# A change to a kernel

A Trainium2 kernel in raw Bass. Each change is traced through the code before it is run; then its result is given, and at the end why.

## The inputs

From the reference program:

~~~python
kernel_name = 'mk_xattn_ffn_d1_seqx_r8_fc46c3'
~~~

The reference program's inputs, by name, type and shape:

~~~text
x: float32 [32, 56, 512]
ctx_4096: float32 [32, 1500, 512]
L0_xattn_Wq: float32 [1536, 512]
L0_xattn_Wk: float32 [384, 512]
L0_xattn_Wv: float32 [384, 512]
L0_xattn_Wo: float32 [512, 1536]
L0_ffn_W_gate: float32 [512, 8]
L0_ffn_b_gate: float32 [8]
L0_ffn_W_e: float32 [8, 512, 512]
L0_ffn_b_e: float32 [8, 512]
~~~

## The kernel

This version passes the check below. Parts that the changes do not touch are left out, as marked.

~~~python
from contextlib import ExitStack
import concourse.bass as bass
from concourse import mybir
F32 = mybir.dt.float32
F32R = mybir.dt.float32r
U32 = mybir.dt.uint32
ALU = mybir.AluOpType
ACT = mybir.ActivationFunctionType
AX = mybir.AxisListType
P = 128
B, Q, D = 32, 56, 512
S = 1500
H, KV, HD = 16, 4, 96
G = H // KV
E = 8
EPS = 1e-5
SCALE = float(HD) ** -0.5
KT = D // P
# ... lines 19 to 24 left out
KTILES = KD // P
# ... lines 26 to 33 left out
NVT = S // VT
GROUPS = 4
# ... lines 36 to 46 left out
PARTS = 2 * HALVES
UNITS = 7
NU = KV * UNITS
SBANKS = 4
AHEAD = 3
# ... lines 52 to 54 left out
OT = ROWS // P
HT = HH // P
HEAD_PIECES = [(0, 0, 96, 0), (0, 96, 32, 1), (1, 0, 64, 1), (1, 64, 64, 2), (2, 0, 32, 2), (2, 32, 96, 3)]
TERMS = ((0, 0), (0, 1), (1, 0))
def wait_apart(eng, sem, value, waited):
    eng.wait_ge(sem, value)
    eng.sem_inc(waited, 1)
def f(ap):
    return ap.bitcast(F32)
def load_ctx(sp, stream, io, b, n, first=False):
# ... lines 65 to 75 left out
    hi, lo = (p[:, c, k:k + KH] for p in stream["parts"])
    pool.tensor_tensor(lo, stream["raw"][:, n % RAW], f(hi), ALU.subtract).then_inc(stream["lo"], 1)
def project(nc, w, stream, io, scratch):
    with ExitStack() as ctx:
        sb = lambda name, shape, dt=F32: ctx.enter_context(nc.sbuf_tensor(name, shape, dt))
        sem = lambda name: ctx.enter_context(nc.semaphore(name))
        w_raw = sb("w_raw", [P, 2, KT, KD])
        wq = [sb(f"wq_{n}", [P, KT, HH], F32R) for n in ("hi", "lo")]
        x = sb("x_group", [RT, GT, D])
        xn = sb("x_normed", [RT, GT, D])
        stats = sb("ln_stats", [RT, GT, 6])
        mv = sb("ln_mean_var", [RT, GT, 2])
        std = sb("ln_std", [RT, GT])
        rstd = sb("ln_rstd", [RT, GT])
        eps = sb("eps_p", [P, 1])
        ident = sb("ident_p", [P, P])
        xt = [sb(f"xt_{n}", [P, KT, GR], F32R) for n in ("hi", "lo")]
        out = [sb(f"proj_out_{n}", [P, OSLOTS, GR], F32R) for n in ("hi", "lo")]
        pt = [ctx.enter_context(nc.psum_tensor(f"ps_xt{i}", [P, GR], F32)) for i in range(KT)]
        po = [ctx.enter_context(nc.psum_tensor(f"ps_out{i}", [P, GR], F32)) for i in range(OBANKS)]
        waited = sem("waited_p")
        x_loaded = sem("x_loaded")
        w_loaded = [sem(f"w_loaded{i}") for i in range(2)]
        consts = sem("consts_ready")
        stats_done, mv_done, std_done, rstd_done = sem("stats_done"), sem("mv_done"), sem("std_done"), sem("rstd_done")
        normed = sem("normed")
        turned = sem("turned")
        xt_hi, xt_lo = sem("xt_hi_ready"), sem("xt_lo_ready")
        w_hi, w_lo = sem("w_hi_ready"), sem("w_lo_ready")
        out_done = sem("out_done")
        out_hi, out_lo = sem("out_hi_ready"), sem("out_lo_ready")
        stored = [sem(f"stored{i}") for i in range(OSLOTS)]
        xg = io["x"].rearrange("(g t r) d -> g r t d", t=GT, r=RT)
        qk_d = [s.rearrange("m (g c) -> g m c", c=GR) for s in scratch["qk"]]
        v_d = [s.rearrange("(g t r) n -> g t r n", t=GT, r=RT) for s in scratch["v"]]
        cols = lambda i: slice(i * KD, (i + 1) * KD)
        w_from = [io["wq"][:, :, cols(i)] for i in range(WQP)] + [io["wk"], io["wv"]]
        w_to = [[t[:, :, cols(i)] for t in wq] for i in range(WQP)] + [[t[:] for t in w[n]] for n in ("wk", "wv")]
        def uses(i):
            return len(range(i, NOUT, OSLOTS))
        with nc.Block() as block:
# ... lines 117 to 127 stand in the diff
                    for n in range(NOUT):
                        if not more and n < 3 * LOADS and n % 3 == 0:
                            load_ctx(sp, stream, io, 0, n // 3, first=True)
                        sp.wait_ge(out_lo, g * NOUT + n + 1)
                        for i in range(2):
                            if n < MK:
                                src, dst = f(out[i][:, n % OSLOTS, :]), qk_d[i][g, n * P:(n + 1) * P]
# ... lines 135 to 141 stand in the diff
                    sp.wait_ge(stored[i], 32 * GROUPS * uses(i))
            @block.gpsimd
            def _(pool):
                pool.memset(eps[:], EPS).then_inc(consts, 1)
                pool.memset(ident[:], 0.0).then_inc(consts, 1)
                pool.wait_ge(consts, 2)
                pool.affine_select(out=ident[:], in_=ident[:], compare_op=ALU.not_equal, fill=1.0, base=0,
                                   pattern=[[-1, P]], channel_multiplier=1).then_inc(consts, 1)
# ... lines 150 to 152 left out
            def _(act):
# ... lines 154 to 156 left out
                def split_out(g, n):
                    act.wait_ge(out_done, g * NOUT + n + 1)
                    act.wait_ge(stored[n % OSLOTS], g * (32 * uses(n % OSLOTS)) + 32 * (n // OSLOTS))
                    R, N = (P, GR) if n < MK else (RT, KD)
                    act.copy(out[0][0:R, n % OSLOTS, 0:N], po[n % OBANKS][0:R, 0:N]).then_inc(out_hi, 1)
                def turn(g):
                    for k in range(KT):
                        act.wait_ge(turned, g * KT + k + 1)
                        if k == 0:
                            act.wait_ge(out_done, g * NOUT)
                        act.copy(xt[0][:, k, :], pt[k][:]).then_inc(xt_hi, 1)
                def split_w(i):
                    act.wait_ge(w_loaded[i % 2], 16 * (i // 2) + 16)
                    act.copy(w_to[i][0], w_raw[:, i % 2]).then_inc(w_hi, 1)
                split_w(0)
# ... lines 172 to 189 stand in the diff
            def _(dve):
                def moments(g):
                    dve.wait_ge(x_loaded, g * 16 + 16)
                    for t in range(GT):
                        dve.bn_stats(stats[:, t, :], x[:, t, :]).then_inc(stats_done, 1)
                    for t in range(GT):
                        wait_apart(dve, stats_done, g * GT + t + 1, waited)
                        dve.bn_aggr(mv[:, t, :], stats[:, t, :]).then_inc(mv_done, 1)
                def norm(g):
                    dve.wait_ge(std_done, g + 1)
                    dve.wait_ge(turned, g * KT)
                    dve.reciprocal(rstd[:], std[:]).then_inc(rstd_done, 1)
                    dve.wait_ge(rstd_done, g + 1)
                    for t in range(GT):
                        dve.tensor_scalar(xn[:, t, :], x[:, t, :], mv[:, t, 0:1], rstd[:, t:t + 1],
                                          ALU.subtract, ALU.mult).then_inc(normed, 1)
                def split_out(g, n):
                    dve.wait_ge(out_hi, g * NOUT + n + 1)
                    R, N = (P, GR) if n < MK else (RT, KD)
                    dve.tensor_tensor(out[1][0:R, n % OSLOTS, 0:N], po[n % OBANKS][0:R, 0:N],
                                      f(out[0][0:R, n % OSLOTS, 0:N]), ALU.subtract).then_inc(out_lo, 1)
                def turn(g):
                    for k in range(KT):
                        dve.wait_ge(xt_hi, g * KT + k + 1)
                        dve.tensor_tensor(xt[1][:, k, :], pt[k][:], f(xt[0][:, k, :]), ALU.subtract).then_inc(xt_lo, 1)
                def split_w(i):
                    dve.wait_ge(w_hi, i + 1)
                    dve.tensor_tensor(w_to[i][1], w_raw[:, i % 2], f(w_to[i][0]), ALU.subtract).then_inc(w_lo, 1)
                moments(0)
# ... lines 219 to 236 stand in the diff
            def _(pe):
                pe.wait_ge(consts, 3)
                def turn(g):
                    pe.wait_ge(normed, g * GT + GT)
                    pe.wait_ge(xt_lo, g * KT)
                    for k in range(KT):
                        for t in range(GT):
                            mm = pe.transpose(pt[k][:, t * RT:(t + 1) * RT], xn[:, t, k * P:(k + 1) * P], ident[0:RT, 0:RT])
                        mm.then_inc(turned, 1)
                def product(g, n):
                    pe.wait_ge(out_lo, g * NOUT + max(n - OBANKS + 1, 0))
                    last = 3 * KT - 1
                    for j in range(3 * KT):
# ... lines 250 to 252 left out
                        if n < MK:
                            stat = wq[a][:, k, n * P:(n + 1) * P] if n < MQ else w["wk"][a][:, k, (n - MQ) * P:(n - MQ + 1) * P]
                            mm = pe.matmul(po[n % OBANKS][:, :], stat, xt[b][:, k, :], start=(j == 0), stop=(j == last))
                        else:
                            t = n - MK
                            mm = pe.matmul(po[n % OBANKS][0:RT, 0:KD], xt[a][:, k, t * RT:(t + 1) * RT], w["wv"][b][:, k, :],
                                           start=(j == 0), stop=(j == last))
                    mm.then_inc(out_done, 1)
                def group(g, more):
                    for n in range(NOUT):
                        if n % KTILES == 0 and n <= MK:
                            pe.wait_ge(w_lo, n // KTILES + 1)
                        product(g, n)
                        if n == NOUT - 4 and more:
                            turn(g + 1)
# ... lines 268 to 271 left out
def attend(nc, w, stream, io, scratch):
    with ExitStack() as ctx:
        sb = lambda name, shape, dt=F32: ctx.enter_context(nc.sbuf_tensor(name, shape, dt))
        sem = lambda name: ctx.enter_context(nc.semaphore(name))
        ct = stream["parts"]
        kt = [sb("keys_hi", [HD, KV, SL], F32R), sb("keys_lo", [HD + 1, KV, SL], F32R)]
        vt_hi = sb("values_hi", [VT, NVT + 1, KV, HD + 1], F32R)
# ... lines 279 to 281 left out
        prs = [sb(f"probs_{n}", [VT, PRING, 2 * GQ], F32R) for n in ("hi", "lo")]
# ... lines 283 to 286 left out
        ones = sb("ones_a", [HALF, P], F32R)
# ... lines 288 to 294 left out
        consts = sem("consts_ready_a")
# ... lines 296 to 302 left out
        stored = [sem(f"att_stored{i}") for i in range(2)]
# ... lines 304 to 307 left out
        with nc.Block() as block:
            @block.sync
            def _(sp):
# ... lines 311 to 331 left out
                with sp.Fori(0, B - 1) as b:
# ... lines 333 to 337 left out
                    sp.wait_ge(pv_done, b * NU + NU)
                    load_v(b + 1)
                store(B - 1)
                for i in range(2):
                    sp.wait_ge(stored[i], B * KV // 2 * 32)
            @block.gpsimd
            def _(pool):
                pool.memset(negident[:], 0.0).then_inc(cleared, 1)
# ... lines 346 to 351 stand in the diff
            @block.scalar
            def _(act):
                def keys(b, c, i):
                    s = slice(c * CS, (c + 1) * CS)
                    n = c * KTILES + i
                    act.wait_ge(proj_done, b * NPROJ + n + 1)
                    act.copy(kt[0][0:HD, i, s], pproj[n % 2][0:HD, 0:CS]).then_inc(proj_hi, 1)
                    act.copy(kt[0][i * PIECE:(i + 1) * PIECE, KTILES, s], pproj[n % 2][HD:P, 0:CS]).then_inc(proj_hi, 1)
# ... lines 360 to 363 left out
                def exp(b, u):
                    j = u % UNITS
                    R, N = (VT, 2 * GQ) if j < UNITS - 1 else (Q, GQ)
                    act.wait_ge(scores_done, b * NU + u + 1)
                    act.wait_ge(p_lo, b * NU + max(u - PRING + 1, 0))
                    act.activation(pr[0:R, u % PRING, 0:N], psc[0:R, u % SBANKS, 0:N], ACT.Exp, scale=SCALE).then_inc(exp_done, 1)
                def probs_hi(b, u):
                    j = u % UNITS
                    R, N = (VT, 2 * GQ) if j < UNITS - 1 else (Q, GQ)
                    act.wait_ge(exp_done, b * NU + u + 1)
                    act.wait_ge(pv_done, b * NU + max(u - PRING + 1, 0))
                    act.copy(prs[0][0:R, u % PRING, 0:N], pr[0:R, u % PRING, 0:N]).then_inc(p_hi, 1)
# ... lines 376 to 379 left out
                def batch(b, more):
                    for c in range(CHUNKS):
                        for i in range(KTILES):
                            keys(b, c, i)
                    for t in range(NVT):
                        values(b, t)
                        if more and t in (4, 8):
                            act.wait_ge(proj_done, b * NPROJ + CHUNKS * KTILES + t)
# ... lines 388 to 400 stand in the diff
                            take_out(b, (u - 9) // UNITS)
                    take_out(b, KV - 1)
                with act.Fori(0, B - 1) as b:
                    batch(b, True)
# ... lines 405 to 414 stand in the diff
                    dve.wait_ge(proj_hi, b * NHI + 2 * n + 1)
                    dve.tensor_tensor(kt[1][0:HD, i, s], pproj[n % 2][0:HD, 0:CS], f(kt[0][0:HD, i, s]), ALU.subtract)
                    piece = slice(i * PIECE, (i + 1) * PIECE)
                    dve.wait_ge(proj_hi, b * NHI + 2 * n + 2)
                    dve.tensor_tensor(kt[1][piece, KTILES, s], pproj[n % 2][HD:P, 0:CS], f(kt[0][piece, KTILES, s]),
                                      ALU.subtract).then_inc(proj_lo, 1)
                def values(b, t):
                    n = CHUNKS * KTILES + t
                    dve.wait_ge(proj_hi, b * NHI + NHI - NVT + t + 1)
                    dve.tensor_tensor(vt_lo[:, t], pproj[n % 2][0:VT, 0:KD].rearrange("p (h d) -> p h d", d=HD),
                                      f(vt_hi[:, t, :, 0:HD]), ALU.subtract).then_inc(proj_lo, 1)
                def part_max(b, p):
                    dve.wait_ge(maxmm_done, b * PARTS + p + 1)
                    N = MAXCOLS[p % 2][1]
# ... lines 429 to 434 stand in the diff
                    for i in range(2):
                        shape = [HALF, KV, HALF]
                        dve.tensor_tensor(mdiag[:, i, :].rearrange("p (a b) -> p a b", a=KV),
                                          negident[:].unsqueeze(1).broadcast_to(shape),
                                          mrow[:, i * KV:(i + 1) * KV].unsqueeze(2).broadcast_to(shape),
                                          ALU.mult).then_inc(mdiag_done, 1)
                def probs_lo(b, u):
                    j = u % UNITS
                    R, N = (VT, 2 * GQ) if j < UNITS - 1 else (Q, GQ)
                    dve.wait_ge(p_hi, b * NU + u + 1)
                    dve.tensor_tensor(prs[1][0:R, u % PRING, 0:N], pr[0:R, u % PRING, 0:N], f(prs[0][0:R, u % PRING, 0:N]),
                                      ALU.subtract).then_inc(p_lo, 1)
                with dve.Fori(0, B) as b:
                    for c in range(CHUNKS):
# ... lines 449 to 465 stand in the diff
                        pe.wait_ge(ctx_lo, b * LOADS + (c + 1) * HALVES_C)
                    pe.wait_ge(proj_lo, b * NPROJ + max(n - 1, 0))
                    for j in range(3 * KT):
                        a, v = TERMS[j % 3]
                        mm = pe.matmul(pproj[n % 2][:, 0:CS], w["wk"][a][:, j // 3, i * P:(i + 1) * P], ct[v][:, c, j // 3, :],
                                       start=(j == 0), stop=(j == 3 * KT - 1))
                    mm.then_inc(proj_done, 1)
                def project_values(b, t, part):
# ... lines 474 to 478 left out
                    for j in range(part * half, part * half + half):
                        a, v = TERMS[j % 3]
                        mm = pe.matmul(pproj[n % 2][0:VT, 0:KD], ct[a][:, t // VTC, j // 3, s], w["wv"][v][:, j // 3, :],
# ... lines 482 to 501 left out
                def scores(b, u):
                    h, j = u // UNITS, u % UNITS
                    if u < SBANKS:
                        pe.wait_ge(max_done, b * PARTS + PARTS)
                    else:
                        pe.wait_ge(exp_done, b * NU + u - SBANKS + 1)
                    tiles = (2 * j, 2 * j + 1) if j < UNITS - 1 else (NVT,)
                    for n, t in enumerate(tiles):
                        s = slice(t * VT, min((t + 1) * VT, SL))
                        R = s.stop - s.start
                        o = psc[0:R, u % SBANKS, n * GQ:(n + 1) * GQ]
                        c = slice(h * GQ, (h + 1) * GQ)
                        pe.matmul(o, kt[0][:, h, s], q[0][0:HD, c], start=True, stop=False)
                        pe.matmul(o, kt[0][:, h, s], q[1][:, c], start=False, stop=False)
                        if u == 0 and n == 0:
                            pe.wait_ge(mneg_done, b + 1)
                        mm = pe.matmul(o, kt[1][:, h, s], q[0][:, c], start=False, stop=True)
                    mm.then_inc(scores_done, 1)
                def weigh(b, u):
# ... lines 521 to 529 left out
                    for n, t in enumerate(tiles):
                        R = VT if t < NVT else Q
                        c = slice(n * GQ, (n + 1) * GQ)
                        o = pav[0:HD + 1, h % 2, 0:GQ]
                        hi, lo = (x[0:R, u % PRING, c] for x in prs)
                        pe.matmul(o, vt_hi[0:R, t, h], hi, start=(t == 0), stop=False)
                        pe.matmul(pav[0:HD, h % 2, 0:GQ], vt_lo[0:R, t, h], hi, start=False, stop=False)
                        mm = pe.matmul(o, vt_hi[0:R, t, h], lo, start=False, stop=(t == NVT))
                    mm.then_inc(pv_done, 1)
                with pe.Fori(0, B) as b:
                    for c in range(CHUNKS):
                        for i in range(KTILES):
                            project_keys(b, c, i)
                    for t in range(NVT):
                        for part in range(2):
# ... lines 545 to 553 stand in the diff
                            scores(b, u + AHEAD)
                        weigh(b, u)
def combine(nc, io, scratch):
    with ExitStack() as ctx:
        sb = lambda name, shape, dt=F32: ctx.enter_context(nc.sbuf_tensor(name, shape, dt))
        sem = lambda name: ctx.enter_context(nc.semaphore(name))
        wo_raw = sb("wo_raw", [P, HT, D])
        wo = [sb(f"wo_{n}", [P, HT, D], F32R) for n in ("hi", "lo")]
        wg = sb("w_gate", [P, KT, E])
        bg = sb("b_gate", [1, E])
        ones = sb("ones_g", [1, P])
        ident = sb("ident_g", [P, P])
        iota_u = sb("iota_u", [P, E], mybir.dt.int32)
        iota = sb("iota_f", [P, E])
        eps = sb("eps_g", [P, 1])
# ... lines 569 to 575 stand in the diff
        xn = sb("xn_g", [P, D])
        xt = sb("xt_g", [P, 2, KT, P])
# ... lines 578 to 601 stand in the diff
            def _(sp):
                def load(t, s):
                    cols = bass.ds(t * P, P)
                    sp.dma_start(att[:, s], att_v[:, :, cols]).then_inc(loaded[s], 16)
                    sp.dma_start(x[:, s], x_v[t]).then_inc(loaded[s], 16)
                    for k, p0, n, h in HEAD_PIECES:
                        src = scratch["rz"][:, cols].rearrange("(a h) r -> h a r", h=4)[h:h + 1]
# ... lines 609 to 627 stand in the diff
                        sp.wait_ge(x1_done, t + 1)
                        load(t + 2, s)
                    store(t, s)
                with sp.Fori(0, OT // 2 - 1) as i:
                    for s in range(2):
                        tile(2 * i + s, s, True)
                for s in range(2):
                    tile(OT - 2 + s, s, False)
                for s in range(2):
                    sp.wait_ge(stored[s], 32 * OT // 2)
            @block.gpsimd
            def _(pool):
                pool.memset(eps[:], EPS).then_inc(consts, 1)
                pool.memset(ones[:], 1.0).then_inc(consts, 1)
                pool.memset(ident[:], 0.0).then_inc(consts, 1)
                pool.iota(iota_u[:], pattern=[[1, E]], base=0, channel_multiplier=0).then_inc(consts, 1)
                pool.wait_ge(consts, 4)
# ... lines 645 to 739 stand in the diff
        sem = lambda name: ctx.enter_context(nc.semaphore(name))
        BANKS, YRING = 4, 2
        we_raw = sb("we_raw", [P, 2, KT, D])
        we = [sb(f"we_{n}", [P, E, KT, D], F32R) for n in ("hi", "lo")]
        be_raw = sb("be_raw", [E, D])
        be_lo = sb("be_lo", [E, D], F32R)
        be = sb("be", [2 * E, D], F32R)
        pick_f = sb("pick_f", [2 * E, E, P])
        pick = sb("pick", [2 * E, E, P], F32R)
        xt = sb("xt_e", [P, 2, KT, P])
        xs = [sb(f"xs_{n}", [P, 2, KT, P], F32R) for n in ("hi", "lo")]
        x1 = sb("x1_e", [P, 2, D + E])
        y = sb("y", [P, YRING, D])
        acc = sb("acc", [P, 2, D])
        po = [ctx.enter_context(nc.psum_tensor(f"ps_e{i}", [P, D], F32)) for i in range(BANKS)]
        w_loaded = [sem(f"we_loaded{i}") for i in range(2)]
        b_loaded, b_moved = sem("be_loaded"), sem("be_moved")
        loaded = [sem(f"tile_loaded{i}") for i in range(2)]
        consts = sem("consts_e")
        w_hi, w_lo, b_hi, b_lo = sem("we_hi_ready"), sem("we_lo_ready"), sem("be_hi_ready"), sem("be_lo_ready")
        x_hi, x_lo = sem("xs_hi_ready"), sem("xs_lo_ready")
        e_done, relu_done, acc_done = sem("expert_done"), sem("relu_done"), sem("acc_done")
        stored = [sem(f"out_stored{i}") for i in range(2)]
        out_v = out_d.rearrange("(t r) d -> t r d", r=P)
        with nc.Block() as block:
# ... lines 765 to 779 left out
                def tile(t, s, more):
                    sp.wait_ge(acc_done, t * E + E)
                    if more:
                        load(t + 2, s)
                    sp.dma_start(out_v[t], acc[:, s]).then_inc(stored[s], 16)
# ... lines 785 to 792 left out
            def _(pool):
                pool.memset(pick_f[:], 0.0).then_inc(consts, 1)
                for n in range(2):
                    pool.wait_ge(consts, n + 1)
                    pool.affine_select(out=pick_f[:], in_=pick_f[:], compare_op=ALU.not_equal, fill=1.0, base=-E * n,
                                       pattern=[[-1, E], [0, P]], channel_multiplier=1).then_inc(consts, 1)
            @block.scalar
            def _(act):
# ... lines 801 to 821 stand in the diff
                    tile(OT // 2 - 1, s, s == 0)
            @block.vector
            def _(dve):
                def split(t, s):
                    dve.wait_ge(x_hi, t + 1)
                    dve.tensor_tensor(xs[1][:, s], xt[:, s], f(xs[0][:, s]), ALU.subtract).then_inc(x_lo, 1)
                split(0, 0)
                dve.wait_ge(b_hi, 1)
# ... lines 830 to 848 stand in the diff
                    tile(OT // 2 - 1, s, s == 0)
# ... lines 850 to 856 stand in the diff
                        pe.wait_ge(x_lo, t + 1)
                        for e in range(E):
                            pe.wait_ge(w_lo, e + 1)
                            pe.wait_ge(relu_done, t * E + max(e - BANKS + 1, 0))
# ... lines 861 to 866 stand in the diff
        "qk": [nc.dram_tensor(f"qk_{n}", (HH + KD, ROWS), F32, kind="Internal").ap() for n in ("hi", "lo")],
        "v": [nc.dram_tensor(f"v_{n}", (ROWS, KD), F32, kind="Internal").ap() for n in ("hi", "lo")],
        "att": nc.dram_tensor("att_t", (HH, ROWS), F32, kind="Internal").ap(),
        "z": nc.dram_tensor("sums", (H, ROWS), F32, kind="Internal").ap(),
        "rz": nc.dram_tensor("inverse_sums", (H, ROWS), F32, kind="Internal").ap(),
        "x1": nc.dram_tensor("x1_gate", (OT, P, D + E), F32, kind="Internal").ap(),
        "xt": nc.dram_tensor("xt_normed", (OT, P, KT * P), F32, kind="Internal").ap(),
    }
    scratch["xt"] = scratch["xt"].rearrange("t p (k r) -> t p k r", k=KT)
    with ExitStack() as ctx:
        w = {name: [ctx.enter_context(nc.sbuf_tensor(f"{name}_{n}", [P, KT, KD], F32R)) for n in ("hi", "lo")]
             for name in ("wk", "wv")}
        sem = lambda name: ctx.enter_context(nc.semaphore(name))
        stream = {
            "raw": ctx.enter_context(nc.sbuf_tensor("ctx_raw", [P, RAW, KH, CS], F32)),
            "parts": [ctx.enter_context(nc.sbuf_tensor(f"ctx_{n}", [P, CHUNKS, KT, CS], F32R)) for n in ("hi", "lo")],
            "loaded": [sem(f"ctx_loaded{i}") for i in range(RAW)],
            "hi": sem("ctx_hi_ready"), "lo": sem("ctx_lo_ready"),
# ... lines 885 to 914 left out
    io = {k: nc.dram_tensor(f"in_{k}", v.shape, F32, kind="ExternalInput").ap() for k, v in arrays.items()}
# ... lines 916 to 919 left out
~~~

## The check

Each version is built for the chip and then run in the instruction-level simulator with its race detector on. The run must end, and the outputs must be finite and agree with the reference within bounds. A version can fail by a data race, a semaphore race, a deadlock, NaN or inf, wrong values, a read of memory that it has not written, or a refusal by the build. The simulator fills memory that was never written with NaN and refuses most reads of bytes that still belong to an earlier tile. The race detector takes semaphore waits and drains, with what follows from them, as order. Queue order serves between TensorE's matmuls and transposes, except in the row-tile case below; on another engine it does not order a compute instruction's write after an earlier compute instruction's read, whatever the distance. It also counts as data races, when nothing orders them, two engines on one PSUM bank and 32-partition quadrant, reads included; two matmuls from different row tiles of one tiling mode into one bank and quadrant; and two Pool instructions in which different Q7 cores both read or both write the same 16 partitions, the cores being counted from each operand's start partition. A wait on an engine's compute instruction covers its earlier compute instructions. Most reads of SBUF or PSUM bytes last written under another tensor's name are refused, padding included.

## Change 1, to the kernel above

~~~diff
--- before.py
+++ after.py
@@ -117,11 +117,13 @@
             @block.sync
             def _(sp):
                 sp.dma_start(x[:], xg[0]).then_inc(x_loaded, 16)
-                for i, src in enumerate(w_from):
+                def load_w(i):
                     if i >= 2:
                         sp.wait_ge(w_lo, i - 1)
-                    sp.dma_start(w_raw[:, i % 2], src).then_inc(w_loaded[i % 2], 16)
-                def group(g, more):
+                    sp.dma_start(w_raw[:, i % 2], w_from[i]).then_inc(w_loaded[i % 2], 16)
+                for i in range(4):
+                    load_w(i)
+                def group(g, more, first=False):
                     if more:
                         sp.wait_ge(normed, g * GT + GT)
                         sp.dma_start(x[:], xg[g + 1]).then_inc(x_loaded, 16)
@@ -135,7 +137,10 @@
                             else:
                                 src, dst = f(out[i][0:RT, n % OSLOTS, 0:KD]), v_d[i][g, n - MK]
                             sp.dma_start(dst, src).then_inc(stored[n % OSLOTS], 16)
-                with sp.Fori(0, GROUPS - 1) as g:
+                        if first and n in (2, 5):
+                            load_w(n // 3 + 4)
+                group(0, True, first=True)
+                with sp.Fori(1, GROUPS - 1) as g:
                     group(g, True)
                 group(GROUPS - 1, False)
                 for i in range(OSLOTS):
@@ -172,18 +177,20 @@
                 act.wait_ge(consts, 3)
                 norm_scale(0)
                 turn(0)
-                for i in range(1, len(w_to)):
-                    split_w(i)
-                def group(g, more):
+                split_w(1)
+                def group(g, more, first=False):
                     for n in range(NOUT):
                         split_out(g, n)
+                        if first and n % KTILES == 1 and n // KTILES + 2 < len(w_to):
+                            split_w(n // KTILES + 2)
                         if n == 6 and more:
                             norm_scale(g + 1)
                         if not more and n < 3 * LOADS and n % 3 == 2:
                             split_ctx_hi(act, stream, 0, n // 3)
                     if more:
                         turn(g + 1)
-                with act.Fori(0, GROUPS - 1) as g:
+                group(0, True, first=True)
+                with act.Fori(1, GROUPS - 1) as g:
                     group(g, True)
                 group(GROUPS - 1, False)
             @block.vector
@@ -219,18 +226,20 @@
                 split_w(0)
                 norm(0)
                 turn(0)
-                for i in range(1, len(w_to)):
-                    split_w(i)
-                def group(g, more):
+                split_w(1)
+                def group(g, more, first=False):
                     for n in range(NOUT):
                         split_out(g, n)
+                        if first and n % KTILES == 1 and n // KTILES + 2 < len(w_to):
+                            split_w(n // KTILES + 2)
                         if n == 4 and more:
                             moments(g + 1)
                         if n == 8 and more:
                             norm(g + 1)
                     if more:
                         turn(g + 1)
-                with dve.Fori(0, GROUPS - 1) as g:
+                group(0, True, first=True)
+                with dve.Fori(1, GROUPS - 1) as g:
                     group(g, True)
                 group(GROUPS - 1, False)
             @block.tensor
@@ -346,6 +355,9 @@
                 pool.wait_ge(cleared, 1)
                 pool.affine_select(out=negident[:], in_=negident[:], compare_op=ALU.not_equal, fill=-1.0, base=0,
                                    pattern=[[-1, HALF]], channel_multiplier=1).then_inc(consts, 1)
+                pool.memset(f(ones[:]), 1.0).then_inc(consts, 1)
+                pool.memset(f(kt[1][HD:HD + 1]), 1.0).then_inc(consts, 1)
+                pool.memset(f(vt_hi[:, :, :, HD:HD + 1]), 1.0).then_inc(consts, 1)
                 with pool.Fori(1, B) as b:
                     for n in range(LOADS):
                         split_ctx_lo(pool, stream, b, n)
@@ -388,13 +400,14 @@
                             for n in range(t // VTC * HALVES_C - HALVES_C, t // VTC * HALVES_C):
                                 split_ctx_hi(act, stream, b + 1, n)
                         if t == NVT - 2:
+                            exp(b, 0)
+                        if t == NVT - 3:
                             act.wait_ge(mb_done, b + 1)
                             act.copy(q[0][HD:HD + 1, :], pav[HD:HD + 1, :, 0:KV * HALF]).then_inc(mneg_done, 1)
-                    for u in range(NU + 1):
+                    for u in range(1, NU + 1):
                         if u < NU:
                             exp(b, u)
-                        if u >= 1:
-                            probs_hi(b, u - 1)
+                        probs_hi(b, u - 1)
                         if u in (8, 12) and more:
                             split_ctx_hi(act, stream, b + 1, u // 4 + 2)
                         if u >= 9 and (u - 9) % UNITS == AHEAD - 2:
@@ -405,10 +418,6 @@
                 batch(B - 1, False)
             @block.vector
             def _(dve):
-                dve.memset(f(ones[:]), 1.0).then_inc(consts, 1)
-                dve.memset(f(vt_hi[:, :, :, HD:HD + 1]), 1.0).then_inc(consts, 1)
-                dve.memset(f(kt[1][HD:HD + 1]), 1.0).then_inc(consts, 1)
-                dve.wait_ge(consts, 4)
                 def keys(b, c, i):
                     s = slice(c * CS, (c + 1) * CS)
                     n = c * KTILES + i
@@ -429,6 +438,7 @@
                     k = 2 * (p % 2)
                     dve.tensor_reduce(mpart[:, p // 2, p % 2:p % 2 + 1], psc[0:HALF, k:k + 2, 0:N], AX.XY, ALU.max).then_inc(max_done, 1)
                 def row_max(b):
+                    dve.wait_ge(consts, 4)
                     dve.wait_ge(max_done, b * PARTS + PARTS)
                     dve.tensor_tensor(mrow[:], mpart[:, :, 0], mpart[:, :, 1], ALU.max).then_inc(mrow_done, 1)
                     dve.wait_ge(mrow_done, b + 1)
@@ -449,17 +459,17 @@
                         for i in range(KTILES):
                             keys(b, c, i)
                     for t in range(NVT):
+                        if 2 * t < PARTS:
+                            part_max(b, 2 * t)
                         values(b, t)
-                        for p in (2 * t, 2 * t + 1):
-                            if p < PARTS:
-                                part_max(b, p)
+                        if 2 * t < PARTS:
+                            part_max(b, 2 * t + 1)
                         if 2 * t + 2 == PARTS:
                             row_max(b)
                     for u in range(NU):
                         probs_lo(b, u)
             @block.tensor
             def _(pe):
-                pe.wait_ge(consts, 4)
                 def project_keys(b, c, i):
                     n = c * KTILES + i
                     if i == 0:
@@ -545,9 +555,11 @@
                             project_values(b, t, part)
                             if 2 * t + part < PARTS:
                                 max_scores(b, 2 * t + part)
-                        if t == NVT - 3:
+                        if t == NVT - 4:
                             spread_max(b)
-                    for u in range(AHEAD):
+                        if t == NVT - 2:
+                            scores(b, 0)
+                    for u in range(1, AHEAD):
                         scores(b, u)
                     for u in range(NU):
                         if u + AHEAD < NU:
@@ -569,7 +581,7 @@
         att = sb("att", [P, 2, HT, P])
         rz = sb("inv_sums", [P, 2, HT, P])
         an = sb("att_scaled", [P, HT, P])
-        ats = [sb(f"att_{n}", [P, HT, P], F32R) for n in ("hi", "lo")]
+        ats = [sb(f"att_{n}", [P, 2, HT, P], F32R) for n in ("hi", "lo")]
         x = sb("x_rows", [P, 2, D])
         x1 = sb("x1", [P, 2, D + E])
         stats, mv, std, rstd = sb("stats_g", [P, 6]), sb("mv_g", [P, 2]), sb("std_g", [P, 1]), sb("rstd_g", [P, 1])
@@ -578,24 +590,27 @@
         lg = sb("logits", [P, E])
         top, topi = sb("top", [P, E]), sb("top_index", [P, E], U32)
         topf = sb("top_index_f", [P, E])
-        sel = sb("selected", [P, E])
+        sel = sb("selected", [P, 2, E])
         po = [ctx.enter_context(nc.psum_tensor(f"ps_o{i}", [P, D], F32)) for i in range(2)]
         pt = ctx.enter_context(nc.psum_tensor("ps_t", [P, KT, P], F32))
         pg = ctx.enter_context(nc.psum_tensor("ps_g", [P, E], F32))
         loaded = [sem(f"rows_loaded{i}") for i in range(2)]
-        w_loaded, small_loaded, consts = sem("wo_loaded"), sem("small_loaded"), sem("consts_g")
+        w_loaded = [sem(f"wo_loaded{i}") for i in range(3)]
+        small_loaded, consts = sem("small_loaded"), sem("consts_g")
         w_hi, w_lo = sem("wo_hi_ready"), sem("wo_lo_ready")
         scaled, a_hi, a_lo = sem("att_scaled_done"), sem("att_hi_ready"), sem("att_lo_ready")
         o_done, x1_done = sem("o_done"), sem("x1_done")
         waited = sem("waited_g")
-        chain, std_done, normed = sem("dve_chain"), sem("std_done_g"), sem("normed_g")
+        stats_done, aggregated, std_done, rstd_done = sem("stats_done_g"), sem("aggregated"), sem("std_done_g"), sem("rstd_done_g")
+        normed = sem("normed_g")
+        logits_ready, top_ready, index_ready = sem("logits_ready"), sem("top_ready"), sem("index_ready")
+        index_f_ready, sel_ready = sem("index_f_ready"), sem("sel_ready")
         turned, xt_done, g_done, gate_done = sem("turned_g"), sem("xt_ready"), sem("gate_logits"), sem("gate_done")
         stored = [sem(f"rows_stored{i}") for i in range(2)]
         z_loaded, inverted, rz_stored = sem("sums_loaded"), sem("sums_inverted"), sem("inverse_stored")
         sums = sb("sums_sb", [P, H * ROWS // P])
         att_v = scratch["att"].rearrange("(k p) r -> p k r", p=P)
         x_v = io["x"].rearrange("(t r) d -> t r d", r=P)
-        CHAIN = 9
         ROW_LOADS = 16 * (2 + len(HEAD_PIECES))
         with nc.Block() as block:
             @block.sync
@@ -609,19 +624,21 @@
                         sp.dma_start(rz[p0:p0 + n, s].rearrange("p (a k) r -> p a k r", k=3)[:, :, k, :],
                                      src.broadcast_to([n, HT // 3, P])).then_inc(loaded[s], 16)
                 def store(t, s):
+                    sp.wait_ge(xt_done, t + 1)
+                    sp.dma_start(scratch["xt"][t], xt[:, s]).then_inc(stored[s], 16)
                     sp.wait_ge(gate_done, t + 1)
                     sp.dma_start(scratch["x1"][t], x1[:, s]).then_inc(stored[s], 16)
-                    sp.wait_ge(xt_done, t + 1)
-                    sp.dma_start(scratch["xt"][t], xt[:, s]).then_inc(stored[s], 16)
                 flat = lambda ap: ap.rearrange("h (a n) -> (h a) n", n=H * ROWS // P)
                 sp.dma_start(sums[:], flat(scratch["z"])).then_inc(z_loaded, 16)
+                for i in range(3):
+                    third = slice(i * HT // 3, (i + 1) * HT // 3)
+                    sp.dma_start(wo_raw[:, third], io["wo"][:, third]).then_inc(w_loaded[i], 16)
+                sp.dma_start(wg[:], io["wg"]).then_inc(small_loaded, 16)
+                sp.dma_start(bg[:], io["bg"]).then_inc(small_loaded, 16)
                 sp.wait_ge(inverted, 1)
                 sp.dma_start(flat(scratch["rz"]), sums[:]).then_inc(rz_stored, 16)
                 sp.wait_ge(rz_stored, 16)
                 load(0, 0)
-                sp.dma_start(wo_raw[:], io["wo"]).then_inc(w_loaded, 16)
-                sp.dma_start(wg[:], io["wg"]).then_inc(small_loaded, 16)
-                sp.dma_start(bg[:], io["bg"]).then_inc(small_loaded, 16)
                 load(1, 1)
                 def tile(t, s, more):
                     if more:
@@ -645,95 +662,129 @@
                 pool.affine_select(out=ident[:], in_=ident[:], compare_op=ALU.not_equal, fill=1.0, base=0,
                                    pattern=[[-1, P]], channel_multiplier=1).then_inc(consts, 1)
                 pool.tensor_copy(iota[:], iota_u[:]).then_inc(consts, 1)
+                with pool.Fori(0, OT // 2) as i:
+                    for s in range(2):
+                        t = 2 * i + s
+                        pool.wait_ge(loaded[s], i * ROW_LOADS + ROW_LOADS)
+                        pool.wait_ge(a_lo, t)
+                        pool.tensor_tensor(an[:], att[:, s], rz[:, s], ALU.mult).then_inc(scaled, 1)
             @block.scalar
             def _(act):
-                act.wait_ge(consts, 6)
-                act.wait_ge(w_loaded, 16)
                 for k in range(3):
+                    act.wait_ge(w_loaded[k], 16)
                     third = slice(k * HT // 3, (k + 1) * HT // 3)
                     act.copy(wo[0][:, third], wo_raw[:, third]).then_inc(w_hi, 1)
-                def split(t):
+                act.wait_ge(consts, 6)
+                def split(t, s):
                     act.wait_ge(scaled, t + 1)
-                    act.wait_ge(o_done, t)
-                    act.copy(ats[0][:], an[:]).then_inc(a_hi, 1)
-                def spread(t):
-                    act.wait_ge(chain, t * CHAIN + 2)
+                    act.wait_ge(o_done, t - 1)
+                    act.copy(ats[0][:, s], an[:]).then_inc(a_hi, 1)
+                def deviation(t):
+                    act.wait_ge(aggregated, t + 1)
                     act.activation(std[:], mv[:, 1:2], ACT.Sqrt, bias=eps[:]).then_inc(std_done, 1)
-                with act.Fori(0, OT // 2) as i:
+                def turn(t, s):
+                    act.wait_ge(turned, t + 1)
+                    act.wait_ge(stored[s], (t - s) * 16)
+                    act.copy(xt[:, s], pt[:]).then_inc(xt_done, 1)
+                def finish(t, s, more):
+                    deviation(t)
+                    if more:
+                        split(t + 2, s)
+                    turn(t, s)
+                act.wait_ge(scaled, 1)
+                act.copy(ats[0][:, 0], an[:]).then_inc(a_hi, 1)
+                split(1, 1)
+                with act.Fori(0, OT // 2 - 1) as i:
                     for s in range(2):
-                        t = 2 * i + s
-                        split(t)
-                        spread(t)
-                        act.wait_ge(turned, t + 1)
-                        act.wait_ge(stored[s], 32 * i)
-                        act.copy(xt[:, s], pt[:]).then_inc(xt_done, 1)
+                        finish(2 * i + s, s, True)
+                for s in range(2):
+                    finish(OT - 2 + s, s, False)
             @block.vector
             def _(dve):
                 dve.wait_ge(z_loaded, 16)
                 dve.reciprocal(sums[:], sums[:]).then_inc(inverted, 1)
-                dve.wait_ge(consts, 6)
                 for k in range(3):
                     dve.wait_ge(w_hi, k + 1)
                     third = slice(k * HT // 3, (k + 1) * HT // 3)
                     dve.tensor_tensor(wo[1][:, third], wo_raw[:, third], f(wo[0][:, third]), ALU.subtract).then_inc(w_lo, 1)
-                def scale(t, i, s):
-                    dve.wait_ge(loaded[s], i * ROW_LOADS + ROW_LOADS)
-                    dve.wait_ge(a_lo, t)
-                    dve.tensor_tensor(an[:], att[:, s], rz[:, s], ALU.mult).then_inc(scaled, 1)
-                with dve.Fori(0, OT // 2) as i:
+                dve.wait_ge(consts, 6)
+                def split(t, s):
+                    dve.wait_ge(a_hi, t + 1)
+                    dve.tensor_tensor(ats[1][:, s], an[:], f(ats[0][:, s]), ALU.subtract).then_inc(a_lo, 1)
+                def norm(t, s):
+                    dve.wait_ge(o_done, t + 1)
+                    dve.wait_ge(stored[s], (t - s) * 16)
+                    dve.tensor_tensor(x1[:, s, 0:D], po[s][:], x[:, s], ALU.add).then_inc(x1_done, 1)
+                    dve.wait_ge(x1_done, t + 1)
+                    dve.bn_stats(stats[:], x1[:, s, 0:D]).then_inc(stats_done, 1)
+                    wait_apart(dve, stats_done, t + 1, waited)
+                    dve.bn_aggr(mv[:], stats[:]).then_inc(aggregated, 1)
+                    dve.wait_ge(std_done, t + 1)
+                    dve.reciprocal(rstd[:], std[:]).then_inc(rstd_done, 1)
+                    dve.wait_ge(rstd_done, t + 1)
+                    dve.wait_ge(turned, t)
+                    dve.tensor_scalar(xn[:], x1[:, s, 0:D], mv[:, 0:1], rstd[:], ALU.subtract, ALU.mult).then_inc(normed, 1)
+                def gate(t, s):
+                    dve.wait_ge(g_done, t + 1)
+                    dve.tensor_copy(lg[:], pg[:]).then_inc(logits_ready, 1)
+                    wait_apart(dve, logits_ready, t + 1, waited)
+                    dve.max(top[:], lg[:]).then_inc(top_ready, 1)
+                    wait_apart(dve, top_ready, t + 1, waited)
+                    dve.max_index(topi[:], top[:], lg[:]).then_inc(index_ready, 1)
+                    dve.wait_ge(index_ready, t + 1)
+                    dve.tensor_copy(topf[:], topi[:]).then_inc(index_f_ready, 1)
+                    dve.wait_ge(index_f_ready, t + 1)
+                    for n in range(2):
+                        dve.tensor_scalar(sel[:, n, :], iota[:], topf[:, n:n + 1], 0.5, ALU.is_equal, ALU.mult).then_inc(sel_ready, 1)
+                    dve.wait_ge(sel_ready, 2 * t + 2)
+                    dve.tensor_tensor(x1[:, s, D:D + E], sel[:, 0, :], sel[:, 1, :], ALU.add).then_inc(gate_done, 1)
+                def finish(t, s, more):
+                    norm(t, s)
+                    if more:
+                        split(t + 2, s)
+                    gate(t, s)
+                for t in range(2):
+                    split(t, t)
+                with dve.Fori(0, OT // 2 - 1) as i:
                     for s in range(2):
-                        t = 2 * i + s
-                        at = lambda k: t * CHAIN + k
-                        scale(t, i, s)
-                        dve.wait_ge(a_hi, t + 1)
-                        dve.tensor_tensor(ats[1][:], an[:], f(ats[0][:]), ALU.subtract).then_inc(a_lo, 1)
-                        dve.wait_ge(o_done, t + 1)
-                        dve.wait_ge(stored[s], 32 * i)
-                        dve.tensor_tensor(x1[:, s, 0:D], po[s][:], x[:, s], ALU.add).then_inc(x1_done, 1)
-                        dve.wait_ge(x1_done, t + 1)
-                        dve.bn_stats(stats[:], x1[:, s, 0:D]).then_inc(chain, 1)
-                        wait_apart(dve, chain, at(1), waited)
-                        dve.bn_aggr(mv[:], stats[:]).then_inc(chain, 1)
-                        dve.wait_ge(std_done, t + 1)
-                        dve.reciprocal(rstd[:], std[:]).then_inc(chain, 1)
-                        dve.wait_ge(chain, at(3))
-                        dve.wait_ge(turned, t)
-                        dve.tensor_scalar(xn[:], x1[:, s, 0:D], mv[:, 0:1], rstd[:], ALU.subtract, ALU.mult).then_inc(normed, 1)
-                        dve.wait_ge(g_done, t + 1)
-                        dve.tensor_copy(lg[:], pg[:]).then_inc(chain, 1)
-                        wait_apart(dve, chain, at(4), waited)
-                        dve.max(top[:], lg[:]).then_inc(chain, 1)
-                        wait_apart(dve, chain, at(5), waited)
-                        dve.max_index(topi[:], top[:], lg[:]).then_inc(chain, 1)
-                        dve.wait_ge(chain, at(6))
-                        dve.tensor_copy(topf[:], topi[:]).then_inc(chain, 1)
-                        dve.wait_ge(chain, at(7))
-                        dve.tensor_scalar(sel[:], iota[:], topf[:, 0:1], 0.5, ALU.is_equal, ALU.mult).then_inc(chain, 1)
-                        dve.tensor_scalar(lg[:], iota[:], topf[:, 1:2], 0.5, ALU.is_equal, ALU.mult).then_inc(chain, 1)
-                        dve.wait_ge(chain, at(9))
-                        dve.tensor_tensor(x1[:, s, D:D + E], sel[:], lg[:], ALU.add).then_inc(gate_done, 1)
+                        finish(2 * i + s, s, True)
+                for s in range(2):
+                    finish(OT - 2 + s, s, False)
             @block.tensor
             def _(pe):
                 pe.wait_ge(consts, 6)
                 pe.wait_ge(small_loaded, 32)
-                with pe.Fori(0, OT // 2) as i:
-                    for s in range(2):
-                        t = 2 * i + s
-                        pe.wait_ge(a_lo, t + 1)
-                        pe.wait_ge(w_lo, 3)
-                        n = 3 * HT
-                        for j in range(n):
-                            a, v = TERMS[j % 3]
-                            mm = pe.matmul(po[s][:], ats[a][:, j // 3, :], wo[v][:, j // 3, :], start=(j == 0), stop=(j == n - 1))
-                        mm.then_inc(o_done, 1)
-                        pe.wait_ge(normed, t + 1)
-                        for k in range(KT):
-                            mm = pe.transpose(pt[:, k, :], xn[:, k * P:(k + 1) * P], ident[:])
-                        mm.then_inc(turned, 1)
-                        pe.wait_ge(xt_done, t + 1)
-                        for k in range(KT):
-                            pe.matmul(pg[:], xt[:, s, k, :], wg[:, k, :], start=(k == 0), stop=False)
-                        pe.matmul(pg[:], ones[:], bg[:], start=False, stop=True).then_inc(g_done, 1)
+                def turn(t):
+                    pe.wait_ge(normed, t + 1)
+                    for k in range(KT):
+                        mm = pe.transpose(pt[:, k, :], xn[:, k * P:(k + 1) * P], ident[:])
+                    mm.then_inc(turned, 1)
+                def logits(t, s):
+                    pe.wait_ge(xt_done, t + 1)
+                    pe.wait_ge(logits_ready, t)
+                    for k in range(KT):
+                        pe.matmul(pg[:], xt[:, s, k, :], wg[:, k, :], start=(k == 0), stop=False)
+                    pe.matmul(pg[:], ones[:], bg[:], start=False, stop=True).then_inc(g_done, 1)
+                def output(t, s, first=False):
+                    pe.wait_ge(a_lo, t + 1)
+                    n = 3 * HT
+                    for j in range(n):
+                        if first and j % (n // 3) == 0:
+                            pe.wait_ge(w_lo, j // (n // 3) + 1)
+                        mm = pe.matmul(po[s][:], ats[TERMS[j % 3][0]][:, s, j // 3, :], wo[TERMS[j % 3][1]][:, j // 3, :],
+                                       start=(j == 0), stop=(j == n - 1))
+                        if not first and j == n // 2:
+                            turn(t - 1)
+                        if not first and j == 3 * n // 4:
+                            logits(t - 1, 1 - s)
+                    mm.then_inc(o_done, 1)
+                output(0, 0, first=True)
+                with pe.Fori(0, OT // 2 - 1) as i:
+                    for s in (1, 0):
+                        output(2 * i + 2 - s, s)
+                output(OT - 1, 1)
+                turn(OT - 1)
+                logits(OT - 1, 1)
 def experts(nc, io, scratch, out_d):
     with ExitStack() as ctx:
         sb = lambda name, shape, dt=F32: ctx.enter_context(nc.sbuf_tensor(name, shape, dt))
@@ -801,21 +852,27 @@
                 def split(t, i, s):
                     act.wait_ge(loaded[s], i * 32 + 32)
                     act.copy(xs[0][:, s], xt[:, s]).then_inc(x_hi, 1)
+                def split_w(e):
+                    act.wait_ge(w_loaded[e % 2], 16 * (e // 2) + 16)
+                    act.copy(we[0][:, e], we_raw[:, e % 2]).then_inc(w_hi, 1)
                 split(0, 0, 0)
+                split_w(0)
                 act.wait_ge(b_loaded, 16)
                 act.copy(be[0:E, :], be_raw[:]).then_inc(b_hi, 1)
-                for e in range(E):
-                    act.wait_ge(w_loaded[e % 2], 16 * (e // 2) + 16)
-                    act.copy(we[0][:, e], we_raw[:, e % 2]).then_inc(w_hi, 1)
-                def tile(i, s, more):
+                split_w(1)
+                def tile(i, s, more, first=False):
                     t = 2 * i + s
                     for e in range(E):
+                        if first and e + 2 < E:
+                            split_w(e + 2)
                         act.wait_ge(e_done, t * E + e + 1)
                         act.wait_ge(acc_done, t * E + max(e - 1, 0))
                         act.activation(y[:, e % YRING], po[e % BANKS][:], ACT.Relu, scale=x1[:, s, D + e:D + e + 1]).then_inc(relu_done, 1)
                         if e == 2 and more:
                             split(t + 1, i + s, 1 - s)
-                with act.Fori(0, OT // 2 - 1) as i:
+                for s in range(2):
+                    tile(0, s, True, first=(s == 0))
+                with act.Fori(1, OT // 2 - 1) as i:
                     for s in range(2):
                         tile(i, s, True)
                 for s in range(2):
@@ -830,19 +887,25 @@
                 dve.tensor_tensor(be_lo[:], be_raw[:], f(be[0:E, :]), ALU.subtract).then_inc(b_lo, 1)
                 dve.wait_ge(consts, 3)
                 dve.tensor_copy(pick[:], pick_f[:]).then_inc(consts, 1)
-                for e in range(E):
+                def split_w(e):
                     dve.wait_ge(w_hi, e + 1)
                     dve.tensor_tensor(we[1][:, e], we_raw[:, e % 2], f(we[0][:, e]), ALU.subtract).then_inc(w_lo, 1)
-                def tile(i, s, more):
+                for e in range(2):
+                    split_w(e)
+                def tile(i, s, more, first=False):
                     t = 2 * i + s
                     dve.wait_ge(stored[s], 16 * i)
                     for e in range(E):
+                        if first and e + 2 < E:
+                            split_w(e + 2)
                         dve.wait_ge(relu_done, t * E + e + 1)
                         dve.wait_ge(acc_done, t * E + e)
                         dve.tensor_tensor(acc[:, s], x1[:, s, 0:D] if e == 0 else acc[:, s], y[:, e % YRING], ALU.add).then_inc(acc_done, 1)
                         if e == 2 and more:
                             split(t + 1, 1 - s)
-                with dve.Fori(0, OT // 2 - 1) as i:
+                for s in range(2):
+                    tile(0, s, True, first=(s == 0))
+                with dve.Fori(1, OT // 2 - 1) as i:
                     for s in range(2):
                         tile(i, s, True)
                 for s in range(2):
@@ -850,7 +913,6 @@
             @block.tensor
             def _(pe):
                 pe.wait_ge(consts, 4)
-                pe.wait_ge(b_moved, 16)
                 with pe.Fori(0, OT // 2) as i:
                     for s in range(2):
                         t = 2 * i + s
@@ -861,6 +923,8 @@
                             for j in range(3 * KT):
                                 a, v = TERMS[j % 3]
                                 pe.matmul(po[e % BANKS][:], xs[a][:, s, j // 3, :], we[v][:, e, j // 3, :], start=(j == 0), stop=False)
+                            if e == 0:
+                                pe.wait_ge(b_moved, 16)
                             pe.matmul(po[e % BANKS][:], pick[:, e, :], be[:], start=False, stop=True).then_inc(e_done, 1)
 def build(nc, io, out_d):
     scratch = {
~~~

### Trace

**1. Hunks**
- project SP: weight loads 4 and 5 move into group 0, after n=2 and n=5 (`w_raw`, `w_lo`, `w_loaded`).
- project ACT, DVE: `split_w(2..5)` move into group 0; group 0 is peeled.
- attend Pool: gains three memsets (`ones`, `kt[1]` row 96, `vt_hi` column 96), each incrementing `consts`.
- attend ACT: `mneg` copy moves to t=NVT-3; `exp(b,0)` to t=NVT-2.
- attend DVE: memsets and the opening `consts` wait go; `row_max` waits `consts>=4`; `part_max` reordered.
- attend PE: `consts` wait goes; `spread_max` at NVT-4; `scores(b,0)` at NVT-2.
- combine: `ats` gets two slots, `sel` two rows; new semaphores; `wo` loaded in thirds; scaling moves to Pool; ACT, DVE, PE pipelined.
- experts: `split_w` interleaved into tile 0; `b_moved` wait moves.

**2. project.** KD is taken as KV·HD=384, so KTILES=3; loads 4 and 5 imply six pieces. PE waits `w_lo>=n//3+1` at n=0,3,…; ACT runs `split_w(2,3,4,5)` after n=1,4,7,10. Can a load and a split wait on each other? `load_w(2)` needs `w_lo>=1`, `load_w(3)` needs 2; both come from the prologue. `load_w(4)` after n=2 needs `w_lo>=3`: `split_w(2)` after n=1. `load_w(5)` after n=5 needs 4: `split_w(3)` after n=4, which needs only load 3. ACT's `split_w(4)` at n=7 and `split_w(5)` at n=10 find their loads issued. SP sits on `w_lo>=2` before the x reload, which needs `normed`, given in the prologue; DVE's `moments(1)` at n=4 gets that load. Overwriting `w_raw[:, i%2]` follows DVE's read through `w_lo`, which follows ACT's through `w_hi`. One load per semaphore is in flight. No cycle.

**3. attend memsets on Pool.** The warning on consecutive Pool instructions in the Trainium skill's GPSIMD Engine Reference says the Q7 cores do not hold each other between instructions. The check counts cores from each operand's start partition. Write sets:
- `affine_select` on `negident`: start 0, partitions 0..HALF-1.
- `ones`: [HALF, P], start 0; core k writes 16k...
- `kt[1][96:97]`: start 96, one partition, so core 0 writes partition 96, in the block 96–111.
- `vt_hi[:, :, :, 96:97]`: start 0, VT partitions; core 6 writes 96–111 if VT>96.

**4. Sizes.** UNITS=7 gives six units of two tiles plus tile NVT, so `tiles` covers 0..11 then NVT: NVT=12, VT=1500/12=125. So the `vt_hi` memset has core 6 writing partitions 96–111. GQ=G·Q=224, and the copy `pav[HD:HD+1, :, 0:KV*HALF]` fills KV·GQ=896 columns with two slots of 4·HALF, so HALF=112: `ones` and `negident` also reach block 96–111 through core 6. Is anything between the memsets? The lines are `pool.memset(f(kt[1][HD:HD + 1]), 1.0).then_inc(consts, 1)` followed directly by `pool.memset(f(vt_hi[...]), 1.0)`, with no wait, and none before the `kt[1]` memset either. Core 0 and core 6 both write the same 16 partitions in unordered Pool instructions. That matches the stated race rule on every schedule, though the bytes differ. Before the change these memsets ran on DVE, where the rule has no force.

**5. Removed `consts` waits in attend.** PE reads `ones` in `spread_max` (left out), `kt[1]` row 96 in `scores`, `vt_hi` column 96 in `weigh`. `row_max` waits `consts>=4`, then increments `mdiag_done`; `scores(b,0)` waits `mneg_done` before the `kt[1]` matmul, which follows `mb_done`. The wait inside `spread_max` is left out. All four increments of `consts` now come from Pool, so 4 is unambiguous. Ordering holds if `spread_max` waits `mdiag_done`.

**6. attend reorder.** `spread_max` at t=8 needs `row_max`, at 2t+2=PARTS; the definition of HALVES is left out. `scores(b,0)` at t=10 waits `max_done>=PARTS` before writing `psc` bank 0; `exp(b,0)` on ACT follows `values(b,10)` and the copy at t=9. PE's t=11 projection waits `proj_lo`, not ACT's exp. ACT's `probs_hi(b,u-1)` runs for u=1..NU, the same set as before. DVE's `part_max(2t)` before `values(t)` needs `max_scores(2t)`, issued after part 0 of tile t; the `psc` waits inside `max_scores` are left out. No fault is shown.

**7. combine, Pool scaling.** `an` write for t waits `a_lo>=t`: DVE's read of t-1, itself after ACT's. SP reloads `att`, `rz` for t+2 after `x1_done>=t+1`, which follows `o_done`, `a_lo`, `a_hi`, `scaled`. All operands are SBUF, start 0, fp32; legal on Pool. The Pool loop follows `tensor_copy` with matching cores.

**8. `ats` slots.** ACT `split(t+2,s)` waits `o_done>=t+1`, PE's last read of slot s. `split(1,1)` waits `o_done>=0`. DVE's write follows through `a_hi`. Growth is 2×12×128×4 = 12 KiB per partition.

**9. combine cycle test.** PE `output(t)` mid-way runs `turn(t-1)`, needing `normed>=t`. DVE `norm(t-1)` needs `o_done>=t`, `std_done`, `turned>=t-1`: all earlier. DVE `split(t+1)` needs ACT `split(t+1)`, after `deviation(t-1)`, needing `scaled>=t+2`, needing `a_lo>=t+1` (earlier) and load t+1, issued after `x1_done>=t`. SP reaches it after `store(t-2)`, needing `gate(t-2)`, earlier. ACT `turn(t-1)` then gives `xt_done` for `logits(t-1)`. PE order is 0, then 1,2,…,OT-2, then OT-1, slots matching. It runs through.

**10. PSUM in combine.** `po[s]` rewrite by `output(t+2)` waits `a_lo>=t+3`, after DVE `norm(t)`. `pt` rewrite by `turn(t)` follows `logits(t-1)`'s wait `xt_done>=t`. `pg` waits `logits_ready>=t`. Transposes and logits use other banks than the open `po` group. `stored[s]>=(t-s)*16` equals 32i. `lg`, `top`, `sel` reuse: `norm(t+1)` waits on later DVE instructions (`x1_done`), covering gate t's reads. `std` rewrite follows `aggregated`, after the prior reciprocal. These close.

**11. experts.** ACT tile 0 runs `split_w(e+2)` before relu e; load e+2 depends on `w_lo>=e+1` (SP lines left out), given by DVE before it waits relu e-1... `split_w(e)` on DVE comes at step e-2, so it is available. PE reads `be` only after `b_moved` at e=0, and is ordered afterwards. `be[0:E]` is covered if `b_moved` follows `b_lo`, which is left out. No fault is shown.

**12. Weighing.** The pipelined parts close on printed waits. The certain fault is step 4: the `kt[1][HD:HD + 1]` memset, core 0 at partition 96, unordered against core 6's writes to block 96–111 in the neighbouring `ones` and `vt_hi` memsets. It arises at the start of attend, after a clean project. The forecast is a data race.

Verdict before the run: it fails with a data race (chance of passing: 12 in 100).

### Result

The version failed with a data race.

~~~text
RaceCondition: Serialization hazard (Pool instruction with Q7 core 6 writing SBUF partitions 96-111 then Pool instruction with Q7 core 0 writing SBUF partitions 96-111): the earlier instruction is Pool instruction #17 and engine Pool is only synchronized with Pool instructions through #15 when the current instruction issues; two Q7 cores both reading, or both writing, the same 16 SBUF partitions at the same time can corrupt data and hang the Pool engine (seen on trn2 hardware). Make the Pool engine wait for the earlier instruction's completion before it issues the current one.
Earlier instruction:
I-1822 :  PL Memset out=[dt.float32@ones_a_set:[[128, 112], [1, 128]]] mode=Const constant=1065353216  update:S[consts_ready_a]++1
Current instruction:
I-1823 :  PL Memset out=[dt.float32@keys_lo_set+597504:[[6224, 1], [1, 6224]]] mode=Const constant=1065353216  update:S[consts_ready_a]++1
~~~

## Trying a fix

Step 4 found this fault: instruction #17 is the `ones` memset with core 6, #18 the `kt[1]` memset with core 0, both on partitions 96-111. A repair needs waits on both sides, `consts` at 2 before `kt[1]` and at 3 before `vt_hi`.

~~~diff
--- before.py
+++ after.py
@@ -357,5 +357,7 @@
                                    pattern=[[-1, HALF]], channel_multiplier=1).then_inc(consts, 1)
                 pool.memset(f(ones[:]), 1.0).then_inc(consts, 1)
+                pool.wait_ge(consts, 2)
                 pool.memset(f(kt[1][HD:HD + 1]), 1.0).then_inc(consts, 1)
+                pool.wait_ge(consts, 3)
                 pool.memset(f(vt_hi[:, :, :, HD:HD + 1]), 1.0).then_inc(consts, 1)
                 with pool.Fori(1, B) as b:
~~~

The select and `ones` bring `consts` to 2 and the `kt[1]` memset brings it to 3, so each wait is met by earlier Pool work and no later increment can meet it early. Core 0 is then alone on block 96-111, also against the context loop that follows. The final count stays 4. The remaining risk is a second fault in the left-out `spread_max`, in the tail of attend, or in combine and experts, which have not yet run. The printed waits there close, so a pass is likely. Chance of passing: 81 in 100.

The patched version passed the check.

The pass confirms that waits on both sides of the `kt[1]` memset close the hazard, and that project, attend, combine and experts run clean with the rest of the change; the patched version was not run on a chip. The patch cures the fault with real completion order. It gives up the overlap of the memsets on Pool. Putting the `kt[1]` memset back on DVE would be another place to mend, untested here.

## Why change 1 failed

The rule that decides the case is the check's: two Pool instructions in which different Q7 cores write the same 16 partitions need a completion wait or an explicit drain between them, with cores counted from each operand's start partition. The Trainium skill's GPSIMD Engine Reference confirms that consecutive Pool instructions do not hold the cores together, and the message says that such a pair can corrupt data and hang the Pool engine, as seen on trn2. Before the change these memsets ran on DVE, outside the rule.

The trace in hindsight. The forecast was right. Steps 3 and 4 decided it, by counting cores from the start partition and deriving HALF = 112. Step 4 quoted the later `kt[1]`/`vt_hi` pair and also noted that no wait stands before the `kt[1]` memset; step 12 named `ones`, the neighbour in the reported pair.

Steps 2, 4, 5, 6 and 11 rested on inferred sizes or left-out lines (KD, NVT, HALVES, `spread_max`, `max_scores`, `b_moved`). The patched version differs from the failing one only in two Pool waits and passes, which settles those doubts for the simulator, including the removed `consts` waits.

To carry over. When instructions move onto Pool, list each operand's start partition and extent and work out the core per 16-partition block. Suppose one Pool instruction has an operand starting at partition 96 and another has one that starts at partition 0 and reaches block 96-111. If both operands are written, or both are read, the second instruction must be ordered after the first one's completion, whether or not the two are adjacent in the code. Where the same core serves the shared block in both, this rule asks for no wait.
